# A change to a kernel

A Trainium2 kernel in raw Bass. Each change is traced through the code before it is run; then its result is given, and at the end why.

## The inputs

The reference program's inputs, by name, type and shape:

~~~text
x: float32 [3327, 64]
adj: float32 [3327, 3327]
L0_gnn_W1: float32 [64, 64]
L0_gnn_wih1: float32 [192, 64]
L0_gnn_whh1: float32 [192, 64]
L0_gnn_bih1: float32 [192]
L0_gnn_bhh1: float32 [192]
L0_gnn_W2: float32 [64, 64]
L0_gnn_wih2: float32 [192, 64]
L0_gnn_whh2: float32 [192, 64]
L0_gnn_bih2: float32 [192]
L0_gnn_bhh2: float32 [192]
L1_gnn_W: float32 [64, 64]
L1_gnn_att_self: float32 [8, 8]
L1_gnn_att_neigh: float32 [8, 8]
L1_gnn_bias: float32 [8, 8]
L2_gnn_W0: float32 [64, 64]
L2_gnn_b0: float32 [64]
L2_gnn_W1: float32 [64, 64]
L2_gnn_b1: float32 [64]
L2_gnn_W2: float32 [64, 64]
L2_gnn_b2: float32 [64]
L3_gnn_weight: float32 [64, 64]
L3_gnn_bias: float32 [64]
~~~

## The kernel

This version passes the check below. Parts that the changes do not touch are left out, as marked.

~~~python
from contextlib import ExitStack
import concourse.bass as bass
from concourse import mybir
F32 = mybir.dt.float32
BF16 = mybir.dt.bfloat16
I32 = mybir.dt.int32
I16 = mybir.dt.int16
ALU = mybir.AluOpType
ACT = mybir.ActivationFunctionType
AX_X = mybir.AxisListType.X
P = 128
N = 3327
D = 64
HEADS = 8
HD = D // HEADS
TILES = (N + P - 1) // P
NP = TILES * P
PAIRS = TILES // 2
W = PAIRS * P
BANKS = 4
CH = W // BANKS
# ... lines 22 to 24 left out
LEAD = 2.0 ** -22
MAX_NEIGH = 100
UP = 2.0 ** 27
PASS = "RRSSSRSSRSSSRSSRSSSRSSRSSS"
# ... lines 29 to 43 stand in the diff
    scr_nei = nc.dram_tensor("scr_nei", [HEADS, NP], F32, kind="Internal").ap()
    with ExitStack() as ctx:
        def sb(name, shape, dt=F32):
# ... lines 47 to 58 stand in the diff
        att_nat = sb("att_nat", [P, PAIRS * 4 * HEADS])
        gb = sb("gb", [P, 12])
        gbs = sb("gbs", [P, 6])
        rb = sb("rb", [P, 5 * D])
        ident = sb("ident", [P, P])
# ... lines 64 to 77 stand in the diff
        wbias = sb("wbias", [P, 1])
        acc = ctx.enter_context(nc.psum_tensor("acc", [P, BANKS, 512], F32))
        wk = ctx.enter_context(nc.psum_tensor("wk", [P, BANKS, 512], F32))
# ... lines 81 to 93 stand in the diff
        res_loaded = [sem(f"res_loaded{i}") for i in range(RESIDENT)]
        ring_loaded = [sem(f"ring_loaded{i}") for i in range(RING)]
        l3_loaded = [sem(f"l3_loaded{i}") for i in range(SLOTS)]
        built = sem("built")
        dve_step = sem("dve_step")
        act_step = sem("act_step")
        dve_max = sem("dve_max")
        tile_done = sem("tile_done")
# ... lines 102 to 108 stand in the diff
        pass_act = sem("pass_act")
        pass_dve = sem("pass_dve")
        gate_ps = sem("gate_ps")
        rz_done = sem("rz_done")
# ... lines 113 to 125 stand in the diff
        att_ps = sem("att_ps")
        att_ready = sem("att_ready")
        part_act = sem("part_act")
        part_dve = sem("part_dve")
# ... lines 130 to 135 stand in the diff
        x_dve = sem("x_dve")
        lin_ps = sem("lin_ps")
# ... lines 138 to 146 left out
        def blk(t, k):
            return t[:, k * P:(k + 1) * P]
        def bank_of(k):
            return wk[:, k // 4, (k % 4) * P:(k % 4 + 1) * P]
        def bank_cols(b):
# ... lines 152 to 157 stand in the diff
            if pos in RES_OF:
                eng.wait_ge(res_loaded[RES_OF[pos]], 16)
            else:
                q = STR_OF[pos]
                eng.wait_ge(ring_loaded[q % RING], 16 * (p * PER_SLOT + q // RING + 1))
        def y_tile(t):
            return y[:, (t % PAIRS) * P + (t // PAIRS) * D:(t % PAIRS) * P + (t // PAIRS) * D + D]
        def part_tile(c, t):
            at = (t % PAIRS) * P + (t // PAIRS) * D
            return parts[:, c, at:at + D]
        def norm(dve, link, n, dst, tmp):
            def wide_of(t):
                return t.unsqueeze(2).to_broadcast([P, TILES, D])
            link(dve.tensor_reduce(st_sum[:, :], per_tile(x[:, :]), AX_X, ALU.add))
            link(dve.tensor_scalar(st_sum[:, :], st_sum[:, :], -1.0 / D, None, ALU.mult))
            link(dve.tensor_tensor(per_tile(dst), per_tile(x[:, :]), wide_of(st_sum[:, :]), ALU.add))
            link(dve.tensor_tensor(tmp, dst, dst, ALU.mult))
            link(dve.tensor_reduce(st_var[:, :], per_tile(tmp), AX_X, ALU.add))
            dve.tensor_scalar(st_var[:, :], st_var[:, :], 1.0 / D, EPS, ALU.mult, ALU.add).then_inc(var_ready, 1)
            dve.wait_ge(std_ready, n + 1)
# ... lines 178 to 183 stand in the diff
            def _(sp):
                sp.dma_start(x[:, :], x_nat).then_inc(loaded, 16)
                sp.dma_start(wts[:, :], gru_w).then_inc(weights_loaded, 16)
# ... lines 187 to 193 stand in the diff
                                sp.dma_start(tiles[:, RES_OF[pos], :], adj_t[pos * P:(pos + 1) * P, :]
                                             ).then_inc(res_loaded[RES_OF[pos]], 16)
                            continue
                        q = STR_OF[pos]
                        before = (p, POS_OF[q - RING]) if q >= RING else (p - 1, POS_OF[q - RING + STREAMED])
                        if before[0] == 0:
                            sp.wait_ge(tile_done, before[1] + 1)
# ... lines 201 to 238 stand in the diff
                    for b in (0, 2):
                        act.wait_ge(in_psum[s], b + 1)
                        c0, c1 = bank_cols(b)
                        act.copy(dst[:, c0:c1], wk[:, b, 0:c1 - c0]).then_inc(by_act[s], 1)
                def std(n):
                    act.wait_ge(var_ready, n + 1)
                    act.activation(st_std[:, :], st_var[:, :], ACT.Sqrt).then_inc(std_ready, 1)
                def pass_out(p):
                    act.wait_ge(tile_done, (p + 1) * TILES)
                    for b in (0, 2):
                        act.copy(m_f[:, b * CH:(b + 1) * CH], acc[:, b, 0:CH]).then_inc(pass_act, 1)
                def tanh(l, b):
                    act.wait_ge(q_done, 4 * l + b + 1)
                    act.activation(gate_buf[:, 0, b % 2, :], gate_buf[:, 0, b % 2, :], ACT.Tanh,
                                   bias=gb[:, 6 * l + 2:6 * l + 3]).then_inc(n_done, 1)
                std(0)
                stage("ht0", ht)
# ... lines 256 to 263 stand in the diff
                        elif l == 1:
                            act.wait_ge(ht_done, 4)
# ... lines 266 to 273 left out
                    if l == 0:
                        stage("y1", y)
# ... lines 276 to 292 stand in the diff
                def link(ins):
                    steps[0] += 1
                    ins.then_inc(dve_step, 1)
                    dve.wait_ge(dve_step, steps[0])
                def stage(s, dst):
                    for b in (1, 3):
                        dve.wait_ge(in_psum[s], b + 1)
                        c0, c1 = bank_cols(b)
                        dve.tensor_copy(dst[:, c0:c1], wk[:, b, 0:c1 - c0]).then_inc(by_dve[s], 1)
                def pass_out(p):
                    dve.wait_ge(tile_done, (p + 1) * TILES)
                    for b in (1, 3):
                        dve.tensor_copy(m_f[:, b * CH:(b + 1) * CH], acc[:, b, 0:CH]).then_inc(pass_dve, 1)
                dve.wait_ge(loaded, 16)
                norm(dve, link, 0, h_nat, y)
                stage("ht0", ht)
# ... lines 309 to 313 left out
                for pos in range(TILES):
                    tile_loaded(dve, 0, pos)
                    src = tiles[:, slot_of(pos), :]
                    if pos == 0:
                        dve.tensor_copy(thr[:, :], src).then_inc(dve_max, 1)
                    else:
# ... lines 320 to 326 stand in the diff
                        dve.wait_ge(n_done, 4 * l + b + 1)
                        link(dve.tensor_tensor(d_, cols, n_, ALU.subtract))
                        link(dve.tensor_tensor(d_, d_, z_, ALU.mult))
# ... lines 330 to 336 stand in the diff
                        link(dve.scalar_tensor_tensor(r_, g[:, 2, 0:CH], gb[:, 6 * l + 5:6 * l + 6], r_,
                                                      ALU.add, ALU.mult))
                        dve.tensor_tensor(r_, g[:, 3, 0:CH], r_, ALU.add).then_inc(q_done, 1)
                        if b:
                            finish(b - 1)
# ... lines 342 to 391 stand in the diff
                link(dve.tensor_scalar(tally[:, 2:3], tally[:, 2:3], 1.0, None, ALU.is_gt))
                link(dve.tensor_scalar(tally[:, 3:4], tally[:, 3:4], 0.0, None, ALU.is_lt))
# ... lines 394 to 405 stand in the diff
            def _(pe):
                def transposes(s, src):
                    for k in range(PAIRS):
                        mm = pe.transpose(bank_of(k), blk(src, k), ident[:, :])
                        if k % 4 == 3 or k == PAIRS - 1:
                            mm.then_inc(in_psum[s], 1)
                def to_natural(s, slot):
                    for k in range(PAIRS):
                        mm = pe.matmul(bank_of(k), blk(ht, k), wslot(slot), start=True, stop=True)
# ... lines 415 to 419 left out
                def tile_product(pos, stationary, tile, first, last):
                    for n, w in enumerate(stationary):
                        for b in range(BANKS):
                            for h in range(2):
                                mm = pe.matmul(acc[h * D:(h + 1) * D, b, 0:CH], w,
# ... lines 425 to 439 stand in the diff
                evacuated("ht0")
                to_natural("y0", 0)
                evacuated("y0")
                for l in range(2):
# ... lines 444 to 460 stand in the diff
                            pe.wait_ge(q_done, 4 * l + b - 1)
                        s = GRU_SLOTS * l + 1
                        pe.matmul(g[:, 0, 0:CH], wslot(s + 3), h_, start=True, stop=False)
                        pe.matmul(g[:, 0, 0:CH], wslot(s), m_, start=False, stop=True).then_inc(gate_ps, 1)
                        pe.matmul(g[:, 1, 0:CH], wslot(s + 4), h_, start=True, stop=False)
                        pe.matmul(g[:, 1, 0:CH], wslot(s + 1), m_, start=False, stop=True).then_inc(gate_ps, 1)
                        pe.matmul(g[:, 2, 0:CH], wslot(s + 5), h_, start=True, stop=True).then_inc(gate_ps, 1)
                        pe.matmul(g[:, 3, 0:CH], wslot(s + 2), m_, start=True, stop=True).then_inc(gate_ps, 1)
                    pe.wait_ge(ht_done, 4 * l + 4)
                    if l == 0:
# ... lines 471 to 479 stand in the diff
                to_natural("feats", W1_SLOT)
                pe.wait_ge(wa_ready, 1)
                for k in range(PAIRS):
# ... lines 483 to 522 stand in the diff
                    sp.dma_start(tiles[:, s, :], adj_t[t * P:(t + 1) * P, :]).then_inc(l3_loaded[s], 16)
                sp.wait_ge(x_dve, 4)
                sp.dma_start(out, x[:, :]).then_inc(out_done, 16)
                sp.wait_ge(out_done, 16)
            @block.scalar
            def _(act):
                def std(n):
                    act.wait_ge(var_ready, n + 1)
# ... lines 531 to 540 stand in the diff
                for b in (0, 2):
                    act.wait_ge(in_psum["ht3"], b + 1)
                    c0, c1 = bank_cols(b)
                    act.copy(ht[:, c0:c1], wk[:, b, 0:c1 - c0]).then_inc(by_act["ht3"], 1)
                for b in (0, 2):
                    act.wait_ge(in_psum["sup"], b + 1)
                    c0, c1 = bank_cols(b)
                    act.mul(h_nat[:, c0:c1], wk[:, b, 0:c1 - c0], UP).then_inc(by_act["sup"], 1)
# ... lines 549 to 555 stand in the diff
                    if n >= 4:
# ... lines 557 to 563 left out
            def _(dve):
                steps = [base_steps[0]]
                def link(ins):
                    steps[0] += 1
                    ins.then_inc(dve_step, 1)
                    dve.wait_ge(dve_step, steps[0])
# ... lines 570 to 580 stand in the diff
                        c0, c1 = bank_cols(b)
                        dve.wait_ge(lin_ps, BANKS * l + b + 1)
# ... lines 583 to 588 left out
                for b in (1, 3):
                    dve.wait_ge(in_psum["ht3"], b + 1)
                    c0, c1 = bank_cols(b)
                    dve.tensor_copy(ht[:, c0:c1], wk[:, b, 0:c1 - c0]).then_inc(by_dve["ht3"], 1)
                for b in (1, 3):
                    dve.wait_ge(in_psum["sup"], b + 1)
# ... lines 595 to 607 stand in the diff
                        dve.wait_ge(count_ps, BANKS * (q - 1))
                    dve.tensor_scalar(half_tile[q % 2], tiles[:, q % SLOTS, :], 0.0, None, ALU.not_equal
# ... lines 610 to 629 left out
            def _(pe):
                def transposes(s, src):
                    for k in range(PAIRS):
                        mm = pe.transpose(bank_of(k), blk(src, k), ident[:, :])
# ... lines 634 to 652 stand in the diff
                        if k % 4 == 3 or k == PAIRS - 1:
                            mm.then_inc(lin_ps, 1)
                    pe.wait_ge(lin_done, BANKS * l + BANKS)
                pe.wait_ge(h_ready, 4)
                transposes("ht3", h_nat)
                pe.wait_ge(by_act["ht3"], 2)
                pe.wait_ge(by_dve["ht3"], 2)
                for k in range(PAIRS):
# ... lines 661 to 668 stand in the diff
                    if q:
# ... lines 670 to 672 left out
                    for h in range(2):
                        cols = slice(h * W + b * CH, h * W + (b + 1) * CH)
                        mm = pe.matmul(wk[:, 2 * (n % 2) + h, 0:CH], later[:, :], half_tile[q % 2][:, cols],
# ... lines 676 to 682 left out
                def product(n):
                    q, b = n // BANKS, n % BANKS
                    pe.wait_ge(w_ready, n + 1)
                    for c in range(3):
                        for h in range(2):
                            mm = pe.matmul(acc[h * D:(h + 1) * D, b, 0:CH], part_tile(c, TILES - 1 - q),
                                           w_chunk[:, n % 4, h, :], start=q == 0 and c == 0,
                                           stop=q == TILES - 1 and c == 2)
                    mm.then_inc(chunk_done, 1)
                for n in range(BANKS * TILES + 2):
                    if n < BANKS * TILES:
# ... lines 694 to 703 stand in the diff
    groups = [(g, min(4, TILES - g)) for g in range(0, TILES, 4)]
    G = len(groups)
    with ExitStack() as ctx:
        def sem(name):
            return ctx.enter_context(nc.semaphore(name))
# ... lines 709 to 717 left out
        trans_out = sem("trans_out")
# ... lines 719 to 724 stand in the diff
            def _(pool):
                src = att.rearrange("p (k f s h) -> p k f s h", k=PAIRS, f=2, s=2)
# ... lines 727 to 732 left out
            def _(sp):
                sp.dma_start(feats, scr_feats).then_inc(feats_back, 16)
                sp.wait_ge(nei_saved, 16 * 2 * HEADS)
                with sp.Fori(0, TILES) as t:
                    sp.wait_ge(head_done, HEADS * t + 1)
                    sp.dma_start(a_row, adj_rows[bass.ds(t * P, P), :]).then_inc(row_loaded, 16)
                    with sp.Fori(0, HEADS) as h:
# ... lines 740 to 745 stand in the diff
                with dve.Fori(0, 2) as half:
# ... lines 747 to 833 left out
    rows = [a["L1_gnn_bias"].reshape(-1), a["L2_gnn_b0"], a["L2_gnn_b1"], a["L2_gnn_b2"], a["L3_gnn_bias"]]
# ... lines 835 to 851 left out
~~~

## The check

Each version is built for the chip and then run in the instruction-level simulator with its race detector on. The run must end, and the outputs must be finite and agree with the reference within bounds. A version can fail by a data race, a semaphore race, a deadlock, NaN or inf, wrong values, a read of memory that it has not written, or a refusal by the build. The simulator fills memory that was never written with NaN and refuses most reads of bytes that still belong to an earlier tile. The race detector takes semaphore waits and drains, with what follows from them, as order. Queue order serves between TensorE's matmuls and transposes, except in the row-tile case below; on another engine it does not order a compute instruction's write after an earlier compute instruction's read, whatever the distance. It also counts as data races, when nothing orders them, two engines on one PSUM bank and 32-partition quadrant, reads included; two matmuls from different row tiles of one tiling mode into one bank and quadrant; and two Pool instructions in which different Q7 cores both read or both write the same 16 partitions, the cores being counted from each operand's start partition. A wait on an engine's compute instruction covers its earlier compute instructions. Most reads of SBUF or PSUM bytes last written under another tensor's name are refused, padding included.

## Change 1, to the kernel above

~~~diff
--- before.py
+++ after.py
@@ -29,15 +29,35 @@
 RESIDENT = PASS.count("R")
 STREAMED = PASS.count("S")
 RING = 3
+LAG = 3
 PER_SLOT = STREAMED // RING
 assert len(PASS) == TILES and STREAMED % RING == 0
+PASS2 = "RRSSRSSRSRSSRSSRSRSSRSSRSS"
+STREAMED2 = PASS2.count("S")
 RES_OF = {pos: PASS[:pos].count("R") for pos in range(TILES) if PASS[pos] == "R"}
 STR_OF = {pos: PASS[:pos].count("S") for pos in range(TILES) if PASS[pos] == "S"}
 POS_OF = {q: pos for pos, q in STR_OF.items()}
 SLOTS = RESIDENT + RING
+EXTRA = PASS2.count("R") - RESIDENT
+assert len(PASS2) == TILES and EXTRA == 2
+_early = list(RES_OF) + [POS_OF[STREAMED - 2], POS_OF[STREAMED - 1]]
+_streamed = [t for t in range(TILES) if t not in _early]
+ORDER2 = []
+for _i, _c in enumerate(PASS2):
+    _r = PASS2[:_i].count("R")
+    if _c == "R":
+        ORDER2.append((_early[_r], _r if _r < RESIDENT else SLOTS + _r - RESIDENT, None))
+    else:
+        _q = PASS2[:_i].count("S")
+        ORDER2.append((_streamed[_q], RESIDENT + _q % RING, _q))
+PLACE2 = {q: i for i, (_, _, q) in enumerate(ORDER2) if q is not None}
+TILE2 = {q: t for t, _, q in ORDER2 if q is not None}
+LAST2 = {r: max(q for q in range(STREAMED2) if q % RING == r) for r in range(RING)}
+LOADS2 = [len([q for q in range(STREAMED2) if q % RING == r]) for r in range(RING)]
 GRU_SLOTS = 7
 W1_SLOT, WT1_SLOT, W2_SLOT, W3_SLOT = 0, 1, 2, 5
 LATE_SLOTS = 6
+DVE_SQUARES = 2
 def propagate(nc, x_nat, adj_t, adj_rows, gru_w, late_w, att_w, gru_b, row_b, out):
     scr_thr = nc.dram_tensor("scr_thr", [TILES, P], F32, kind="Internal").ap()
     scr_feats = nc.dram_tensor("scr_feats", [P, W], F32, kind="Internal").ap()
@@ -47,12 +67,10 @@
             return ctx.enter_context(nc.sbuf_tensor(name, shape, dt))
         def sem(name):
             return ctx.enter_context(nc.semaphore(name))
-        tiles = sb("tiles", [P, SLOTS, NP])
+        tiles = sb("tiles", [P, SLOTS + 1, NP])
         x = sb("x", [P, W])
         y_reg = sb("y_reg", [P, 3 * W // 2])
-        ht = sb("ht", [P, W])
-        thr = sb("thr", [P, NP])
-        wide = sb("wide", [P, 5 * W // 2])
+        scratch = sb("scratch", [P, 7 * W // 2])
         wts = sb("wts", [P, 2 * GRU_SLOTS * P])
         att_m = sb("att_m", [P, 4 * HEADS])
         att_wa = sb("att_wa", [P, 4 * HEADS])
@@ -64,14 +82,14 @@
         later = sb("later", [P, P], BF16)
         ones = sb("ones", [P, P], BF16)
         onesf = sb("onesf", [P, 1])
-        two = sb("two", [1, 1])
         st_sum = sb("st_sum", [P, TILES])
         st_var = sb("st_var", [P, TILES])
         st_std = sb("st_std", [P, TILES])
-        row_max = sb("row_max", [P, TILES])
-        row_thr = sb("row_thr", [P, TILES])
-        thr_t = sb("thr_t", [TILES, P])
-        near = sb("near", [P, TILES])
+        place = sb("place", [P, 3 * TILES + D - 3], BF16)
+        place_i = sb("place_i", [P, 2 * TILES], I32)
+        found = sb("found", [P, 3 * TILES])
+        found_at = sb("found_at", [P, TILES])
+        gather_at = sb("gather_at", [P, TILES], I32)
         tally = sb("tally", [P, 8])
         verdict = sb("verdict", [1, 4])
         flag = sb("flag", [1, 1], I32)
@@ -81,13 +99,16 @@
         ring = tiles[:, RESIDENT:SLOTS, :]
         y = y_reg[:, 0:W]
         parts = y_reg[:, :].bitcast(BF16).rearrange("p (c n) -> p c n", c=3)
-        h_nat = wide[:, 0:W]
-        m_f = wide[:, 0:W]
-        gate_buf = wide[:, W:5 * W // 2].rearrange("p (v b n) -> p v b n", v=3, b=2)
-        spare = wide[:, W:2 * W]
-        half_tile = [wide[:, i * W:(i + 1) * W].bitcast(BF16) for i in range(2)]
+        h_nat = scratch[:, 0:W]
+        m_f = scratch[:, 0:W]
+        ht = scratch[:, W:2 * W]
+        gate_buf = scratch[:, 2 * W:7 * W // 2].rearrange("p (v b n) -> p v b n", v=3, b=2)
+        spare = scratch[:, 2 * W:3 * W]
+        thr = tiles[:, SLOTS, :]
+        half_tile = [t.bitcast(BF16) for t in (h_nat, spare)]
         later_sum = [thr[:, i * W:(i + 1) * W].bitcast(BF16) for i in range(2)]
-        w_chunk = ht[:, :].bitcast(BF16).rearrange("p (r h n) -> p r h n", r=4, h=2)
+        found_ps = acc[:, :, :].rearrange("p b n -> p (b n)")[:, 0:W].rearrange("p (t d) -> p t d", d=D)
+        w_chunk = ht.bitcast(BF16).rearrange("p (r h n) -> p r h n", r=4, h=2)
         loaded = sem("loaded")
         weights_loaded = sem("weights_loaded")
         late_loaded = sem("late_loaded")
@@ -102,7 +123,7 @@
         var_ready = sem("var_ready")
         std_ready = sem("std_ready")
         h_ready = sem("h_ready")
-        STAGES = ["ht0", "y0", "y1", "nat0", "ht1", "feats", "nat1", "ht3", "sup", "nat3"]
+        STAGES = ["ht0", "y0", "y1", "nat0", "ht1", "feats", "ht3", "sup", "nat3"]
         in_psum = {s: sem(f"{s}_in_psum") for s in STAGES}
         by_act = {s: sem(f"{s}_by_act") for s in STAGES}
         by_dve = {s: sem(f"{s}_by_dve") for s in STAGES}
@@ -113,13 +134,14 @@
         q_done = sem("q_done")
         n_done = sem("n_done")
         ht_done = sem("ht_done")
-        max_ps = sem("max_ps")
-        max_red = sem("max_red")
-        thr_ready = sem("thr_ready")
-        thr_tps = sem("thr_tps")
-        thr_t_ready = sem("thr_t_ready")
-        thr_loaded = sem("thr_loaded")
-        thr_saved = sem("thr_saved")
+        max_ready = sem("max_ready")
+        find_done = sem("find_done")
+        find_act = sem("find_act")
+        find_dve = sem("find_dve")
+        find_ps = sem("find_ps")
+        find_out = sem("find_out")
+        gather_ready = sem("gather_ready")
+        gathered = sem("gathered")
         feats_saved = sem("feats_saved")
         wa_ps = sem("wa_ps")
         wa_ready = sem("wa_ready")
@@ -130,6 +152,10 @@
         near_done = sem("near_done")
         squared = sem("squared")
         res_squared = sem("res_squared")
+        res_squared_dve = sem("res_squared_dve")
+        extra_loaded = [sem(f"extra_loaded{i}") for i in range(EXTRA)]
+        extra_squared = sem("extra_squared")
+        x_read = sem("x_read")
         tally_ready = sem("tally_ready")
         tally_ps = sem("tally_ps")
         flag_ready = sem("flag_ready")
@@ -152,6 +178,8 @@
             return b * 512, min((b + 1) * 512, W)
         def per_tile(t):
             return t.rearrange("p (t d) -> p t d", d=D)
+        def slot2(slot):
+            return tiles[:, slot, :] if slot <= SLOTS else scratch[:, W:3 * W]
         def slot_of(pos):
             return RES_OF[pos] if pos in RES_OF else RESIDENT + STR_OF[pos] % RING
         def tile_loaded(eng, p, pos):
@@ -178,6 +206,8 @@
             link(dve.reciprocal(st_std[:, :], st_std[:, :]))
             dve.scalar_tensor_tensor(per_tile(dst), per_tile(dst), 0.0, wide_of(st_std[:, :]), ALU.max, ALU.mult
                                      ).then_inc(h_ready, 1)
+        def gate_banks(l, b):
+            return wk if b % 2 == l else acc
         base_steps = [0]
         with nc.Block() as block:
             @block.sync
@@ -187,7 +217,7 @@
                 sp.dma_start(gb[:, :], gru_b).then_inc(weights_loaded, 16)
                 sp.dma_start(rb[:, :], row_b.partition_broadcast(P)).then_inc(weights_loaded, 16)
                 sp.dma_start(att_m[:, :], att_w).then_inc(weights_loaded, 16)
-                for p in range(3):
+                for p in range(2):
                     for pos in range(TILES):
                         if pos in RES_OF:
                             if p == 0:
@@ -201,38 +231,57 @@
                             sp.wait_ge(dve_max, before[1] + 1)
                         elif before[0] == 1:
                             sp.wait_ge(tile_done, TILES + before[1] + 1)
-                        elif before[0] == 2:
                             sp.wait_ge(near_done, before[1] + 1)
                         sp.dma_start(ring[:, q % RING, :], adj_t[pos * P:(pos + 1) * P, :]
                                      ).then_inc(ring_loaded[q % RING], 16)
+                sp.wait_ge(by_act["feats"], 2)
+                sp.wait_ge(by_dve["feats"], 2)
+                sp.dma_start(scr_feats, h_nat).then_inc(feats_saved, 16)
+                for q in range(RING):
+                    last = POS_OF[STREAMED - RING + q]
+                    sp.wait_ge(tile_done, TILES + last + 1)
+                    sp.wait_ge(near_done, last + 1)
+                    t = TILE2[q]
+                    sp.dma_start(ring[:, q, :], adj_t[t * P:(t + 1) * P, :]).then_inc(ring_loaded[q], 16)
+                sp.wait_ge(tally_ready, 5)
+                t = _early[RESIDENT]
+                sp.dma_start(slot2(SLOTS), adj_t[t * P:(t + 1) * P, :]).then_inc(extra_loaded[0], 16)
             @block.gpsimd
             def _(pool):
                 pool.memset(ident[:, :], 0.0).then_inc(built, 1)
                 pool.memset(later[:, :], 1.0).then_inc(built, 1)
                 pool.memset(ones[:, :], 1.0).then_inc(built, 1)
                 pool.memset(onesf[:, :], 1.0).then_inc(built, 1)
-                pool.memset(two[:, :], 2.0).then_inc(built, 1)
-                pool.wait_ge(built, 5)
+                pool.memset(place[:, :], 0.0).then_inc(built, 1)
+                pool.iota(place_i[:, 0:TILES], pattern=[[0, TILES]], base=0, channel_multiplier=1).then_inc(built, 1)
+                pool.iota(place_i[:, TILES:2 * TILES], pattern=[[1, 2], [2, PAIRS]], base=0, channel_multiplier=0
+                          ).then_inc(built, 1)
+                pool.wait_ge(built, 7)
                 pool.affine_select(out=ident[:, :], in_=ident[:, :], compare_op=ALU.not_equal, fill=1.0,
                                    base=0, pattern=[[-1, P]], channel_multiplier=1).then_inc(built, 1)
                 pool.affine_select(out=later[:, :], in_=later[:, :], compare_op=ALU.is_gt, fill=0.0,
                                    base=0, pattern=[[-1, P]], channel_multiplier=1).then_inc(built, 1)
-                pool.wait_ge(built, 7)
+                for i in range(2):
+                    pool.tensor_copy(place[:, 0:3 * TILES].rearrange("p (t v) -> p t v", v=3)[:, :, i],
+                                     place_i[:, i * TILES:(i + 1) * TILES]).then_inc(built, 1)
+                pool.memset(place[:, 0:3 * TILES].rearrange("p (t v) -> p t v", v=3)[:, :, 2], 1.0).then_inc(built, 1)
+                pool.wait_ge(built, 12)
                 pool.affine_select(out=later[:, :], in_=later[:, :], compare_op=ALU.not_equal, fill=-128.0,
                                    base=0, pattern=[[-1, P]], channel_multiplier=1).then_inc(built, 1)
+                pool.wait_ge(dve_max, TILES)
+                pool.partition_all_reduce(thr, thr, P, bass.bass_isa.ReduceOp.max).then_inc(max_ready, 1)
                 pool.wait_ge(gate_ps, 16)
                 pool.dma_start(wts[:, 0:LATE_SLOTS * P], late_w).then_inc(late_loaded, 16)
-                pool.wait_ge(thr_t_ready, 1)
-                pool.dma_start(scr_thr, thr_t[:, :]).then_inc(thr_saved, 16)
-                pool.wait_ge(thr_saved, 16)
-                pool.dma_start(scr_thr[TILES - 1:TILES, P - 1:P], two[:, :]).then_inc(thr_saved, 16)
-                pool.wait_ge(thr_saved, 32)
-                pool.wait_ge(max_red, 7)
-                pool.dma_start(thr[:, :], scr_thr.rearrange("(o t) p -> o (t p)", o=1).partition_broadcast(P)
-                               ).then_inc(thr_loaded, 16)
-                pool.wait_ge(by_act["feats"], 2)
-                pool.wait_ge(by_dve["feats"], 2)
-                pool.dma_start(scr_feats, h_nat).then_inc(feats_saved, 16)
+                pool.wait_ge(feats_saved, 16)
+                pool.wait_ge(gather_ready, 1)
+                pool.wait_ge(att_ps, 1)
+                rows = scr_feats.rearrange("p (t d) -> (p t) d", d=D)
+                for t in range(TILES):
+                    at = (t % PAIRS) * P + (t // PAIRS) * D
+                    pool.indirect_dma_start(ht[:, at:at + D], None, rows,
+                                            bass.IndirectOffsetOnAxis(gather_at[:, t:t + 1], 0)
+                                            ).then_inc(gathered, 16)
+                pool.wait_ge(gathered, 16 * TILES)
             @block.scalar
             def _(act):
                 def stage(s, dst):
@@ -256,8 +305,12 @@
                 stage("y0", y)
                 for l in range(2):
                     pass_out(l)
+                    if l == 1:
+                        act.wait_ge(find_done, TILES)
+                        for b in (0, 2):
+                            act.copy(y[:, b * CH:(b + 1) * CH], wk[:, b, 0:CH]).then_inc(find_act, 1)
                     for b in range(BANKS):
-                        g = wk if b % 2 == 0 else acc
+                        g = gate_banks(l, b)
                         act.wait_ge(gate_ps, 16 * l + 4 * b + 1)
                         if b >= 2:
                             act.wait_ge(ht_done, 4 * l + b - 1)
@@ -276,17 +329,9 @@
                 std(1)
                 stage("ht1", ht)
                 stage("feats", h_nat)
-                act.wait_ge(by_act["feats"], 2)
-                act.wait_ge(by_dve["feats"], 2)
-                act.copy(parts[:, 0, :], h_nat).then_inc(part_act, 1)
-                act.wait_ge(part_dve, 1)
-                act.copy(parts[:, 1, :], spare).then_inc(part_act, 1)
-                for pos in RES_OF:
-                    act.wait_ge(near_done, pos + 1)
-                    act.activation(tiles[:, RES_OF[pos], :], tiles[:, RES_OF[pos], :], ACT.Square
-                                   ).then_inc(res_squared, 1)
-                pass_out(2)
-                stage("nat1", ht)
+                act.wait_ge(near_done, TILES)
+                for i in range(RESIDENT - DVE_SQUARES):
+                    act.activation(tiles[:, i, :], tiles[:, i, :], ACT.Square).then_inc(res_squared, 1)
             @block.vector
             def _(dve):
                 steps = [0]
@@ -320,7 +365,19 @@
                         dve.wait_ge(dve_max, pos)
                         dve.tensor_tensor(thr[:, :], thr[:, :], src, ALU.max).then_inc(dve_max, 1)
                 for l in range(2):
+                    if l == 1:
+                        dve.wait_ge(max_ready, 1)
+                        for pos in range(TILES):
+                            tile_loaded(dve, 1, pos)
+                            if pos >= 2:
+                                dve.wait_ge(find_done, pos - 1)
+                            dve.scalar_tensor_tensor(half_tile[pos % 2], tiles[:, slot_of(pos), :], LEAD, thr,
+                                                     ALU.add, ALU.is_ge).then_inc(near_done, 1)
                     pass_out(l)
+                    if l == 1:
+                        dve.wait_ge(find_done, TILES)
+                        for b in (1, 3):
+                            dve.tensor_copy(y[:, b * CH:(b + 1) * CH], wk[:, b, 0:CH]).then_inc(find_dve, 1)
                     def finish(b):
                         cols = ht[:, b * CH:(b + 1) * CH]
                         n_, z_, d_ = (gate_buf[:, v, b % 2, :] for v in range(3))
@@ -330,7 +387,7 @@
                         link(dve.tensor_tensor(d_, d_, n_, ALU.add))
                         dve.tensor_scalar(cols, d_, 0.0, None, ALU.max).then_inc(ht_done, 1)
                     for b in range(BANKS):
-                        g = wk if b % 2 == 0 else acc
+                        g = gate_banks(l, b)
                         r_ = gate_buf[:, 0, b % 2, :]
                         dve.wait_ge(rz_done, 4 * l + b + 1)
                         dve.wait_ge(gate_ps, 16 * l + 4 * b + 4)
@@ -342,50 +399,33 @@
                     finish(BANKS - 1)
                     if l == 0:
                         stage("y1", y)
-                        for g0 in range(0, TILES, 4):
-                            n = min(4, TILES - g0)
-                            dve.wait_ge(max_ps, g0 // 4 + 1)
-                            dve.tensor_reduce(row_max[:, g0:g0 + n],
-                                              wk[:, g0 // 4 % BANKS, 0:n * P].rearrange("p (t j) -> p t j", t=n),
-                                              AX_X, ALU.max).then_inc(max_red, 1)
-                        dve.wait_ge(max_red, 7)
-                        dve.tensor_scalar(row_thr[:, :], row_max[:, :], -LEAD, None, ALU.add).then_inc(thr_ready, 1)
-                        dve.wait_ge(thr_tps, 1)
-                        dve.tensor_copy(thr_t[:, :], wk[0:TILES, 3, 0:P]).then_inc(thr_t_ready, 1)
                 for b in range(BANKS):
                     dve.wait_ge(in_psum["nat0"], b + 1)
                     c0, c1 = bank_cols(b)
                     ins = dve.tensor_tensor(x[:, c0:c1], wk[:, b, 0:c1 - c0], x[:, c0:c1], ALU.add)
                     ins.then_inc(by_dve["nat0"], 1)
                 dve.wait_ge(by_dve["nat0"], 4)
-                norm(dve, link, 1, h_nat, y)
+                dve.wait_ge(find_ps, 1)
+                dve.tensor_copy(found[:, :].rearrange("p (t v) -> p t v", v=3), found_ps[:, :, 0:3]
+                                ).then_inc(find_out, 1)
+                norm(dve, link, 1, h_nat, spare)
                 stage("ht1", ht)
                 stage("feats", h_nat)
+                dve.wait_ge(find_out, 1)
+                seen = found[:, :].rearrange("p (t v) -> p t v", v=3)
+                link(dve.scalar_tensor_tensor(found_at[:, :], seen[:, :, 0], float(TILES), seen[:, :, 1],
+                                              ALU.mult, ALU.add))
+                dve.tensor_scalar(gather_at[:, :], found_at[:, :], 0.0, float(NP - 1), ALU.max, ALU.min
+                                  ).then_inc(gather_ready, 1)
                 dve.wait_ge(wa_ps, 1)
                 dve.tensor_copy(att_wa[:, :], acc[:, 3, 0:4 * HEADS]).then_inc(wa_ready, 1)
-                dve.wait_ge(part_act, 1)
-                dve.wait_ge(by_dve["feats"], 2)
-                dve.tensor_tensor(spare, h_nat, parts[:, 0, :], ALU.subtract).then_inc(part_dve, 1)
-                dve.wait_ge(part_act, 2)
-                link(dve.tensor_tensor(spare, spare, parts[:, 1, :], ALU.subtract))
-                dve.tensor_copy(parts[:, 2, :], spare).then_inc(part_dve, 1)
                 dve.wait_ge(att_ps, 1)
                 dve.tensor_copy(att_nat[:, :], acc[:, 0, 0:CH]).then_inc(att_ready, 1)
-                dve.wait_ge(thr_loaded, 16)
-                dve.wait_ge(feats_saved, 16)
-                dve.wait_ge(part_dve, 2)
-                for pos in range(TILES):
-                    tile_loaded(dve, 2, pos)
-                    if pos >= 2:
-                        dve.wait_ge(tile_done, 2 * TILES + pos - 1)
-                    dve.scalar_tensor_tensor(half_tile[pos % 2], tiles[:, slot_of(pos), :], 1.0, thr[:, :],
-                                             ALU.mult, ALU.is_ge, accum_out=near[:, pos:pos + 1]
-                                             ).then_inc(near_done, 1)
-                dve.wait_ge(near_done, TILES)
                 dve.wait_ge(att_ready, 1)
-                dve.tensor_reduce(tally[:, 0:1], near[:, :], AX_X, ALU.add).then_inc(tally_ready, 1)
-                dve.tensor_reduce(tally[:, 2:3], row_max[:, :], AX_X, ALU.max).then_inc(tally_ready, 1)
-                dve.tensor_reduce(tally[:, 3:4], row_max[:, :], AX_X, ALU.min).then_inc(tally_ready, 1)
+                link(dve.tensor_scalar(found_at[:, :], seen[:, :, 2], 1.0, None, ALU.not_equal))
+                dve.tensor_reduce(tally[:, 0:1], found_at[:, :], AX_X, ALU.add).then_inc(tally_ready, 1)
+                dve.tensor_reduce(tally[:, 2:3], thr, AX_X, ALU.max).then_inc(tally_ready, 1)
+                dve.tensor_reduce(tally[:, 3:4], thr, AX_X, ALU.min).then_inc(tally_ready, 1)
                 dve.tensor_reduce(tally[:, 4:5], att_nat[:, :], AX_X, ALU.max).then_inc(tally_ready, 1)
                 dve.tensor_reduce(tally[:, 5:6], att_nat[:, :], AX_X, ALU.min).then_inc(tally_ready, 1)
                 dve.wait_ge(tally_ready, 5)
@@ -394,12 +434,13 @@
                 link(dve.tensor_scalar(tally[:, 4:5], tally[:, 4:5], 32.0, None, ALU.is_gt))
                 link(dve.tensor_scalar(tally[:, 5:6], tally[:, 5:6], -32.0, None, ALU.is_lt))
                 dve.tensor_reduce(tally[:, 1:2], tally[:, 2:6], AX_X, ALU.add).then_inc(tally_ready, 1)
-                pass_out(2)
+                for i in range(RESIDENT - DVE_SQUARES, RESIDENT):
+                    dve.tensor_tensor(tiles[:, i, :], tiles[:, i, :], tiles[:, i, :], ALU.mult
+                                      ).then_inc(res_squared_dve, 1)
                 dve.wait_ge(tally_ps, 1)
-                link(dve.tensor_scalar(verdict[:, 0:1], acc[0:1, 3, 0:1], float(N), None, ALU.not_equal))
+                link(dve.tensor_scalar(verdict[:, 0:1], acc[0:1, 3, 0:1], 1.0, None, ALU.not_equal))
                 link(dve.tensor_tensor(verdict[:, 1:2], acc[0:1, 3, 1:2], verdict[:, 0:1], ALU.add))
                 dve.tensor_scalar(flag[:, :], verdict[:, 1:2], 1.0, None, ALU.min).then_inc(flag_ready, 1)
-                stage("nat1", ht)
                 dve.wait_ge(flag_ready, 1)
                 base_steps[0] = steps[0]
             @block.tensor
@@ -425,15 +466,15 @@
                                                tile[:, h * W + b * CH:h * W + (b + 1) * CH],
                                                start=first and n == 0, stop=last and n == len(stationary) - 1)
                     mm.then_inc(tile_done, 1)
-                def row_maxima(g0):
-                    n = min(4, TILES - g0)
-                    if g0 >= 4 * BANKS:
-                        pe.wait_ge(max_red, g0 // 4 - BANKS + 1)
-                    for t in range(g0, g0 + n):
-                        mm = pe.transpose(wk[:, g0 // 4 % BANKS, (t - g0) * P:(t - g0 + 1) * P],
-                                          blk(thr, t), ident[:, :])
-                    mm.then_inc(max_ps, 1)
-                pe.wait_ge(built, 8)
+                def find(pos):
+                    pe.wait_ge(near_done, pos + 1)
+                    for b in range(BANKS):
+                        for h in range(2):
+                            mm = pe.matmul(wk[h * D:(h + 1) * D, b, 0:CH], place[:, 3 * pos:3 * pos + D],
+                                           half_tile[pos % 2][:, h * W + b * CH:h * W + (b + 1) * CH],
+                                           start=pos == 0, stop=pos == TILES - 1)
+                    mm.then_inc(find_done, 1)
+                pe.wait_ge(built, 13)
                 pe.wait_ge(h_ready, 1)
                 transposes("ht0", h_nat)
                 pe.wait_ge(weights_loaded, 64)
@@ -444,17 +485,18 @@
                     for pos in range(TILES):
                         tile_loaded(pe, l, pos)
                         tile_product(pos, [y_tile(pos)], tiles[:, slot_of(pos), :], pos == 0, pos == TILES - 1)
-                        if l == 1 and pos in (1, 4, 7, 10, 13, 16, 19):
-                            row_maxima(4 * ((pos - 1) // 3))
-                        if l == 1 and pos == 22:
-                            pe.wait_ge(thr_ready, 1)
-                            pe.transpose(wk[0:TILES, 3, 0:P], row_thr[:, :], ident[:, :]).then_inc(thr_tps, 1)
+                        if l == 1 and pos >= LAG:
+                            find(pos - LAG)
+                    if l == 1:
+                        for pos in range(TILES - LAG, TILES):
+                            find(pos)
                     pe.wait_ge(pass_act, 2 * l + 2)
                     pe.wait_ge(pass_dve, 2 * l + 2)
-                    if l == 1:
-                        pe.wait_ge(thr_t_ready, 1)
                     for b in range(BANKS):
-                        g = wk if b % 2 == 0 else acc
+                        g = gate_banks(l, b)
+                        if l == 1 and b == 1:
+                            pe.wait_ge(find_act, 2)
+                            pe.wait_ge(find_dve, 2)
                         m_, h_ = m_f[:, b * CH:(b + 1) * CH], ht[:, b * CH:(b + 1) * CH]
                         if b >= 2:
                             pe.wait_ge(rz_done, 4 * l + b - 1)
@@ -471,9 +513,13 @@
                         to_natural("y1", GRU_SLOTS)
                         evacuated("y1")
                 transposes("nat0", ht)
+                for k in range(PAIRS):
+                    mm = pe.transpose(acc[:, k // 4, (k % 4) * P:(k % 4 + 1) * P], blk(y, k), ident[:, :])
+                mm.then_inc(find_ps, 1)
                 pe.wait_ge(h_ready, 2)
                 transposes("ht1", h_nat)
                 pe.wait_ge(late_loaded, 16)
+                pe.wait_ge(find_out, 1)
                 pe.matmul(acc[:, 3, 0:4 * HEADS], wslot(WT1_SLOT), att_m[:, :], start=True, stop=True
                           ).then_inc(wa_ps, 1)
                 evacuated("ht1")
@@ -483,40 +529,36 @@
                     mm = pe.matmul(acc[:, 0, k * 4 * HEADS:(k + 1) * 4 * HEADS], blk(ht, k), att_wa[:, :],
                                    start=True, stop=True)
                 mm.then_inc(att_ps, 1)
-                pe.wait_ge(part_dve, 2)
-                pe.wait_ge(part_act, 2)
-                pe.wait_ge(att_ready, 1)
-                for pos in range(TILES):
-                    pe.wait_ge(near_done, pos + 1)
-                    tile_product(pos, [part_tile(c, pos) for c in range(3)], half_tile[pos % 2],
-                                 pos == 0, pos == TILES - 1)
-                pe.wait_ge(pass_act, 6)
-                pe.wait_ge(pass_dve, 6)
                 pe.wait_ge(tally_ready, 6)
                 pe.matmul(acc[0:1, 3, 0:2], onesf[:, :], tally[:, 0:2], start=True, stop=True).then_inc(tally_ps, 1)
-                transposes("nat1", m_f)
         need_full = nc.values_load(flag[0:1, 0:1], min_val=0, max_val=1)
         with nc.If(need_full != 0):
             full_attention(nc, dict(ring=ring, feats=h_nat, att_nat=att_nat[:, :], out_nat=ht, acc=acc, wk=wk,
-                                    ident=ident, small=tally), adj_rows, scr_feats, scr_nei)
+                                    ident=ident, small=tally), adj_rows, adj_t, scr_feats, scr_nei)
         nc.end_ifs()
         with nc.Block() as block:
             @block.sync
             def _(sp):
-                with sp.Fori(0, 3) as l:
-                    for q in range(STREAMED):
-                        if q >= RING:
-                            sp.wait_ge(tile_done, TILES * l + 3 * TILES + POS_OF[q - RING] + 1)
-                        else:
-                            sp.wait_ge(tile_done, TILES * l + 2 * TILES + POS_OF[q - RING + STREAMED] + 1)
-                        t = POS_OF[q]
-                        sp.dma_start(ring[:, q % RING, :], adj_t[t * P:(t + 1) * P, :]
-                                     ).then_inc(ring_loaded[q % RING], 16)
+                sp.wait_ge(x_read, 1)
+                t = _early[RESIDENT + 1]
+                sp.dma_start(slot2(SLOTS + 1), adj_t[t * P:(t + 1) * P, :]).then_inc(extra_loaded[1], 16)
+                def stream(l, q):
+                    before = PLACE2[q - RING] if q >= RING else PLACE2[LAST2[q]] - TILES
+                    sp.wait_ge(tile_done, TILES * l + (2 * TILES + before + 1))
+                    t = TILE2[q]
+                    sp.dma_start(ring[:, q % RING, :], adj_t[t * P:(t + 1) * P, :]).then_inc(ring_loaded[q % RING], 16)
+                with sp.Fori(0, 2) as l:
+                    for q in range(RING, STREAMED2):
+                        stream(l, q)
+                    for q in (1, 2, 0):
+                        stream(l + 1, q)
+                for q in range(RING, STREAMED2):
+                    stream(2, q)
                 for q in range(TILES):
                     s = q % SLOTS
                     if q < SLOTS:
-                        last = max(pos for pos in range(TILES) if slot_of(pos) == s)
-                        sp.wait_ge(tile_done, 5 * TILES + last + 1)
+                        last = max(i for i, (_, slot, _) in enumerate(ORDER2) if slot == s)
+                        sp.wait_ge(tile_done, 4 * TILES + last + 1)
                     else:
                         sp.wait_ge(mask_ready, q - SLOTS + 1)
                     t = TILES - 1 - q
@@ -531,10 +573,11 @@
                     act.activation(st_std[:, :], st_var[:, :], ACT.Sqrt).then_inc(std_ready, 1)
                 std(2)
                 with act.Fori(0, 3) as l:
-                    for q in range(STREAMED):
-                        act.wait_ge(ring_loaded[q % RING], 16 * PER_SLOT * l + 16 * (3 * PER_SLOT + q // RING + 1))
+                    for q in range(STREAMED2):
+                        act.wait_ge(ring_loaded[q % RING],
+                                    16 * LOADS2[q % RING] * l + 16 * (2 * PER_SLOT + q // RING + 1))
                         act.activation(ring[:, q % RING, :], ring[:, q % RING, :], ACT.Square).then_inc(squared, 1)
-                    act.wait_ge(tile_done, TILES * l + 4 * TILES)
+                    act.wait_ge(tile_done, TILES * l + 3 * TILES)
                     for b in (0, 2):
                         act.copy(m_f[:, b * CH:(b + 1) * CH], acc[:, b, 0:CH]).then_inc(pass_act, 1)
                 std(3)
@@ -549,7 +592,7 @@
                 act.wait_ge(by_act["sup"], 2)
                 act.wait_ge(by_dve["sup"], 2)
                 act.copy(parts[:, 0, :], h_nat).then_inc(part_act, 1)
-                act.wait_ge(part_dve, 3)
+                act.wait_ge(part_dve, 1)
                 act.copy(parts[:, 1, :], spare).then_inc(part_act, 1)
                 for n in range(BANKS * TILES):
                     act.wait_ge(count_ps, n + 1)
@@ -570,11 +613,16 @@
                 def rows(i, tiles_):
                     return rb[:, i * D:(i + 1) * D].unsqueeze(1).to_broadcast([P, tiles_, D])
                 link(dve.memset(wbias[:, :], 128.0 * (MAX_NEIGH - 128)))
-                link(dve.tensor_tensor(per_tile(ht[:, :]), per_tile(ht[:, :]), rows(0, TILES), ALU.add))
-                link(dve.scalar_tensor_tensor(x[:, :], ht[:, :], 0.0, x[:, :], ALU.max, ALU.add))
+                link(dve.tensor_tensor(per_tile(ht), per_tile(ht), rows(0, TILES), ALU.add))
+                dve.scalar_tensor_tensor(x[:, :], ht, 0.0, x[:, :], ALU.max, ALU.add).then_inc(x_read, 1)
+                dve.wait_ge(x_read, 1)
                 norm(dve, link, 2, y, h_nat)
+                for i in range(EXTRA):
+                    dve.wait_ge(extra_loaded[i], 16)
+                    dve.tensor_tensor(slot2(SLOTS + i), slot2(SLOTS + i), slot2(SLOTS + i), ALU.mult
+                                      ).then_inc(extra_squared, 1)
                 with dve.Fori(0, 3) as l:
-                    dve.wait_ge(tile_done, TILES * l + 4 * TILES)
+                    dve.wait_ge(tile_done, TILES * l + 3 * TILES)
                     for b in (1, 3):
                         dve.tensor_copy(m_f[:, b * CH:(b + 1) * CH], acc[:, b, 0:CH]).then_inc(pass_dve, 1)
                     for b in range(BANKS):
@@ -595,13 +643,13 @@
                     c0, c1 = bank_cols(b)
                     dve.tensor_scalar(h_nat[:, c0:c1], wk[:, b, 0:c1 - c0], UP, None, ALU.mult
                                       ).then_inc(by_dve["sup"], 1)
-                dve.wait_ge(part_act, 3)
+                dve.wait_ge(part_act, 1)
                 dve.wait_ge(by_dve["sup"], 2)
                 dve.tensor_tensor(spare, h_nat, parts[:, 0, :], ALU.subtract).then_inc(part_dve, 1)
-                dve.wait_ge(part_act, 4)
+                dve.wait_ge(part_act, 2)
                 link(dve.tensor_tensor(spare, spare, parts[:, 1, :], ALU.subtract))
                 dve.tensor_copy(parts[:, 2, :], spare).then_inc(part_dve, 1)
-                dve.wait_ge(part_dve, 4)
+                dve.wait_ge(part_dve, 2)
                 for q in range(TILES):
                     dve.wait_ge(l3_loaded[q % SLOTS], 16 * (q // SLOTS + 1))
                     if q >= 2:
@@ -634,19 +682,22 @@
                         if k % 4 == 3 or k == PAIRS - 1:
                             mm.then_inc(in_psum[s], 1)
                 pe.wait_ge(h_ready, 3)
-                pe.wait_ge(res_squared, RESIDENT)
+                pe.wait_ge(res_squared, RESIDENT - DVE_SQUARES)
+                pe.wait_ge(res_squared_dve, DVE_SQUARES)
                 with pe.Fori(0, 3) as l:
-                    for pos in range(TILES):
-                        if pos in STR_OF:
-                            pe.wait_ge(squared, STREAMED * l + STR_OF[pos] + 1)
+                    for i, (t, slot, q) in enumerate(ORDER2):
+                        if q is not None:
+                            pe.wait_ge(squared, STREAMED2 * l + q + 1)
+                        elif slot >= SLOTS:
+                            pe.wait_ge(extra_squared, slot - SLOTS + 1)
                         for b in range(BANKS):
                             for h in range(2):
-                                mm = pe.matmul(acc[h * D:(h + 1) * D, b, 0:CH], y_tile(pos),
-                                               tiles[:, slot_of(pos), h * W + b * CH:h * W + (b + 1) * CH],
-                                               start=pos == 0, stop=pos == TILES - 1)
+                                mm = pe.matmul(acc[h * D:(h + 1) * D, b, 0:CH], y_tile(t),
+                                               slot2(slot)[:, h * W + b * CH:h * W + (b + 1) * CH],
+                                               start=i == 0, stop=i == TILES - 1)
                         mm.then_inc(tile_done, 1)
-                    pe.wait_ge(pass_act, 2 * l + 8)
-                    pe.wait_ge(pass_dve, 2 * l + 8)
+                    pe.wait_ge(pass_act, 2 * l + 6)
+                    pe.wait_ge(pass_dve, 2 * l + 6)
                     for k in range(PAIRS):
                         mm = pe.matmul(bank_of(k), blk(m_f, k), wts[:, bass.ds(P * l + P * W2_SLOT, P)],
                                        start=True, stop=True)
@@ -661,8 +712,8 @@
                     mm = pe.matmul(bank_of(k), blk(ht, k), wslot(W3_SLOT), start=True, stop=True)
                     if k % 4 == 3 or k == PAIRS - 1:
                         mm.then_inc(in_psum["sup"], 1)
-                pe.wait_ge(part_dve, 4)
-                pe.wait_ge(part_act, 4)
+                pe.wait_ge(part_dve, 2)
+                pe.wait_ge(part_act, 2)
                 def counts(n):
                     q, b = n // BANKS, n % BANKS
                     pe.wait_ge(mask_ready, q + 1)
@@ -694,10 +745,10 @@
                         counts(n)
                     if n >= 2:
                         product(n - 2)
-                pe.wait_ge(pass_act, 14)
-                pe.wait_ge(pass_dve, 14)
+                pe.wait_ge(pass_act, 12)
+                pe.wait_ge(pass_dve, 12)
                 transposes("nat3", m_f)
-def full_attention(nc, b, adj_rows, scr_feats, scr_nei):
+def full_attention(nc, b, adj_rows, adj_t, scr_feats, scr_nei):
     a_row, u, e_t = (b["ring"][:, i, :] for i in range(3))
     feats, att, out_nat = b["feats"], b["att_nat"], b["out_nat"]
     acc, wk, ident, small = b["acc"], b["wk"], b["ident"], b["small"]
@@ -719,6 +770,7 @@
         head_ps = sem("head_ps")
         head_step = sem("head_step")
         head_done = sem("head_done")
+        ring_back = sem("ring_back")
         mx, nmx, z, rz = (small[:, i:i + 1] for i in range(4))
         with nc.Block() as block:
             @block.gpsimd
@@ -740,6 +792,11 @@
                         sp.wait_ge(head_done, HEADS * t + h + 1)
                         sp.dma_start(u, scr_nei[bass.ds(h, 1), :].partition_broadcast(P)
                                      ).then_inc(nei_loaded, 16)
+                sp.wait_ge(head_done, HEADS * TILES + 1)
+                for q in range(RING):
+                    t = TILE2[q]
+                    sp.dma_start(b["ring"][:, q, :], adj_t[t * P:(t + 1) * P, :]).then_inc(ring_back, 16)
+                sp.wait_ge(ring_back, 16 * RING)
             @block.vector
             def _(dve):
                 dve.memset(rz, 0.0).then_inc(head_done, 1)
~~~

### Trace

1. The hunks in order.
   - Constants: LAG, PASS2, ORDER2, PLACE2, LAST2, LOADS2, DVE_SQUARES.
   - SBUF: `tiles` gains a slot. `ht` and `wide` merge into `scratch`. `thr` becomes `tiles[:, SLOTS, :]`. `half_tile` becomes `h_nat` and `spare`.
   - Semaphores: max_ps, thr_* and the like go; find_*, gather*, extra_*, x_read and others come.
   - `slot2` and `gate_banks` are added.
   - SP: two passes instead of three, then feats out, ring preload and one extra tile.
   - Pool: `place` tables, a partition max, and an indirect gather into `ht`.
   - ACT and DVE: the find evacuation, the comparison loop and the squares.
   - PE: `find` into `wk`, transposes into `acc`, and the third product pass removed.
   - Block 3: streams in ORDER2, extras, and shifted counts.
   - full_attention: the ring is reloaded at its end.

2. Constants. PASS has R at 0,1,5,8,12,15,19,22, so RESIDENT = 8, STREAMED = 18, PER_SLOT = 6, SLOTS = 11. PASS2 has 10 R and 16 S, so EXTRA = 2 holds. The extras are tiles 24 and 25. LOADS2 = [6,5,5] and LAST2 = {0:15, 1:13, 2:14}.

3. Does SBUF still fit? W = 1664.
   - tiles 12·13312 = 159744, x 6656, y_reg 9984, scratch 23296: 199680.
   - wts 7168, att_m and att_wa 256, att_nat 1664: 208768.
   - gb, gbs, rb 1352, ident 512, later, ones, onesf 516, st_* 312: 211460.
   - place 278, place_i 208, found 312, found_at 104, gather_at 104: 212466.
   - tally, verdict, flag, wbias 56: 212522.
   The usable space is about 208 KiB, so a few hundred bytes remain. Rounding each tensor up to 32 bytes adds 278, giving 212800, still below. Any allocation in the omitted lines of full_attention is not visible.

4. The new table operands. `place` has 3·26+61 = 139 columns, and the last slice is 75:139, in range. Pool waits `built` 7 before the affine selects and copies, 12 before the last select, and PE waits 13: increments are 7+2+2+1+1 = 13. The count closes.

5. Can the l = 1 find pipeline deadlock? DVE at `pos` waits `find_done, pos - 1`, that is find(pos-2). PE issues find(pos-3) after product(pos). A ring load for tile pos waits near_done of the tile three streamed places earlier, at least 4 positions back (25 needs 21, 24 needs 20, 6 needs 2). near(pos-4) needs find(pos-6), issued after product(pos-3). So PE always has its tile; no cycle.

6. Which bytes do the find operands occupy? `half_tile = [t.bitcast(BF16) for t in (h_nat, spare)]`, with `h_nat = scratch[:, 0:W]` and `m_f = scratch[:, 0:W]`. Thus half_tile[0], used for every even pos, is exactly m_f. half_tile[1] is `scratch[:, 2W:3W]`, the start of gate_buf.

7. Start of the loop: is layer 0 finished with those bytes? PE's layer-0 reads of m_f end with gate_ps 16, and DVE has waited `gate_ps, 16*l + 4*b + 4` = 16 for b = 3. ACT's last tanh on gate_buf is covered by the n_done wait in `finish`. The start is ordered.

8. End of the loop: is anything between the last finds and the new m_f? On PE, pos = 25 runs `tile_product(25)`, which brings tile_done to 52, and only then `find(22)`. After the loop come find(23), find(24), find(25). find(24) reads half_tile[0] over all 2W bf16 columns, the whole of m_f.
   ACT's `pass_out(1)` waits only `act.wait_ge(tile_done, (p + 1) * TILES)` = 52, then does `act.copy(m_f[:, b * CH:(b + 1) * CH], acc[:, b, 0:CH])` for b = 0, 2, writing fp32 columns 0:416 and 832:1248. The line `act.wait_ge(find_done, TILES)` stands after `pass_out(l)`, so it does not guard this write.

9. Could an earlier wait on ACT cover it? ACT's preceding work is layer 0's tanh and `stage("y1", y)`, which wait on nothing from the find loop. tile_done 52 covers PE's earlier instructions, up to find(21), not find(22) or find(24). Nor does it cover DVE's write of half_tile[0] for pos 24, which needs `find_done, 23`, that is find(22), issued after the increment to 52. Hence ACT's copy is unordered against find(22)'s read, DVE's write for pos 24, and find(24)'s read.

10. Does DVE's own side hold? DVE writes pos 25 after `find_done, 24`, so find(23) is complete. Then its `pass_out(1)` waits tile_done 52, already met, and writes m_f columns 416:832 and 1248:1664. find(24) reads these bytes, and find_done 25 is not awaited until after pass_out. This is a second unordered pair. Engines run independent streams and synchronize only by semaphores, as the Trainium skill's architecture page states, so nothing else provides the order.

11. Remaining places, briefly.
    - The ring counts: ring_loaded reaches 12 after two passes and 13 on preload; ACT's first wait is 16·(12+0+1). For l = 1, q = 0: 6+12+1 = 19, matching 18 loads plus `stream(l + 1, 0)`.
    - tile_done starts block 3 at 52, and the final reload waits 104+last+1, consistent with l = 2.
    - `thr` is overwritten by SP after `tally_ready, 5`, past the two thr reductions.
    - slot2(12) covers ht and spare; SP waits `x_read, 1`, after DVE's last ht read.
    - found_ps: thirteen 128-column transposes at flat k·128 give t = 2k+h, matching the iota pattern [[1,2],[2,13]].
    - gate_banks puts layer 1's b = 0 in acc after pass_act and pass_dve 4, and b = 1 in wk after find_act and find_dve 2.

12. Weighing. The m_f overlap with half_tile[0] is on the unconditional path and lacks an ordering on every schedule; the ACT copy may also corrupt the mask and the product result, but the unordered access is met first. The space margin is narrow but positive. The forecast is a data race on the first columns of `scratch` at the end of layer 1's pass.

Verdict before the run: it fails with a data race (chance of passing: 4 in 100).

### Result

The version failed with a data race.

~~~text
RaceCondition: Single-core race (core 0)
WRITE(scratch) without proper synchronization with prior op READ(scratch) which is PE instruction #656, but this WRITE is only synchronized with PE instructions through #655.
Prior Instruction I-1503 :  PE Matmult wait:S[near_done]>=23 out=[dt.float32@wk_set:[[2048, 64], [1, 416]]] in=[dt.bfloat16@scratch_set:[[11648, 128], [1, 416]], dt.bfloat16@place_set+66:[[139, 128], [1, 64]]] start_tensor_calc=False stop_tensor_calc=False tile_size=(128, 64) tile_position=(0, 0) 
Current Instruction I-334 : ACT TensorCopy wait:S[tile_done]>=52 out=[dt.float32@scratch_set:[[5824, 128], [1, 416]]] in=[dt.float32@acc_set:[[2048, 128], [1, 416]]]  update:S[pass_act]++1
~~~

## Trying a fix

Steps 8 to 10: ACT's `tile_done` 52 covers PE only through #655; #656, with `near_done` 23, is find(22). Both `pass_out(1)` writers need `find_done` first. Separately, the gather indexes `gather_at` by tile, though `found_ps` fills it by block 2k+h; that is mended too.

~~~diff
--- before.py
+++ after.py
@@ -280,5 +280,5 @@
                     at = (t % PAIRS) * P + (t // PAIRS) * D
                     pool.indirect_dma_start(ht[:, at:at + D], None, rows,
-                                            bass.IndirectOffsetOnAxis(gather_at[:, t:t + 1], 0)
+                                            bass.IndirectOffsetOnAxis(gather_at[:, at // D:at // D + 1], 0)
                                             ).then_inc(gathered, 16)
                 pool.wait_ge(gathered, 16 * TILES)
@@ -295,4 +295,6 @@
                 def pass_out(p):
                     act.wait_ge(tile_done, (p + 1) * TILES)
+                    if p == 1:
+                        act.wait_ge(find_done, TILES)
                     for b in (0, 2):
                         act.copy(m_f[:, b * CH:(b + 1) * CH], acc[:, b, 0:CH]).then_inc(pass_act, 1)
@@ -347,4 +349,6 @@
                 def pass_out(p):
                     dve.wait_ge(tile_done, (p + 1) * TILES)
+                    if p == 1:
+                        dve.wait_ge(find_done, TILES)
                     for b in (1, 3):
                         dve.tensor_copy(m_f[:, b * CH:(b + 1) * CH], acc[:, b, 0:CH]).then_inc(pass_dve, 1)
~~~

The count `find_done` 26 covers every find and, through its `near_done` waits, every DVE mask write, so both copies into `m_f` are ordered. PE issues all finds before waiting on the copies, so no cycle arises. The gather now pairs destination block 2k+h with index column 2k+h, where the old index would likely give wrong values. No counts or bytes change. Left-out lines and faults the race hid remain the main risk. Chance of passing: 77 in 100.

The patched version passed the check.

The run confirms that the patched version passes; it was not run on a chip. The two `find_done` waits cure the race and give up only the overlap of the `m_f` copies with the last finds. The later `find_done` waits are now redundant. The gather hunk was not run alone, so the pass does not prove it needed, nor that the old index would fail the check. It rests on the printed layout.

## Why change 1 failed

The rule comes from the message and from the Trainium skill's architecture page: engines synchronise only by semaphores, and unsynced concurrent access to the same memory is a real hazard.

Before the change, `tile_product` itself read `half_tile` in the third pass, and `pass_out(2)` waited for `tile_done` 78, which covered each such read.

A chip can be harmed (not run): DVE's mask for pos 24 waits on `find(22)`, so it can land on `m_f` after ACT's copy.

The trace in hindsight. The forecast of a data race was right. Steps 8 and 9 decided it, and both hold.

Recounted: 8 resident and 18 streamed tiles, 212522 bytes with a few hundred left, 13 increments of `built`, and ring counts 13 and 19 all agree with the code.

Step 10's second pair, DVE's copy against `find(24)`, is real in the printed code, though the message names only ACT's copy. The patched version orders it with the DVE `find_done` wait. Step 11 matched the iota values with the block order 2k+h, but did not follow the column index of `gather_at` into the gather. Step 3 left the omitted allocations open; the patched version was built and passed.

To carry over. When reads of a reused buffer move to instructions issued after the increment that guarded them, check that the next writer of those bytes is ordered after the new reads, and after the writes that feed them, before it writes. The readers' own semaphore can give that order, and so can any other wait or drain that covers them.
